# A change to a kernel

A Trainium2 kernel in raw Bass for eight cores. Each change is traced through the code before it is run; then its result is given, and at the end why.

## The inputs

From the reference program:

~~~python
kernel_name = 'mk_adaln_d1_jaxref_r4_1ace7e'
~~~

The reference program's inputs, by name, type and shape, before any split over the cores:

~~~text
L0_attn_hidden_states: float32 [4, 512, 1024]
L0_attn_in_proj_w: float32 [1024, 4096]
L0_attn_conv_w: float32 [2048, 4]
L0_attn_conv_b: float32 [2048]
L0_attn_x_proj_w: float32 [96, 2048]
L0_attn_dt_proj_w: float32 [2048, 64]
L0_attn_dt_bias: float32 [2048]
L0_attn_A_log: float32 [2048, 16]
L0_attn_D_param: float32 [2048]
L0_attn_out_proj_w: float32 [1024, 2048]
L0_attn_dt_ln_w: float32 [64]
L0_attn_B_ln_w: float32 [16]
L0_attn_C_ln_w: float32 [16]
L0_ffn_W_res: float32 [16, 1024]
L0_ffn_W_pre: float32 [4, 1024]
L0_ffn_W_post: float32 [4, 1024]
L0_ffn_H_res_base: float32 [4, 4]
L0_ffn_H_pre_base: float32 [4]
L0_ffn_H_post_base: float32 [4]
L0_ffn_gate: float32 [1]
L0_ffn_W_branch: float32 [256, 256]
L0_c: float32 [4, 1024]
L0_wmod: float32 [1024, 6144]
~~~

## The kernel

This version passes the check below. Parts that the changes do not touch are left out, as marked.

~~~python
from contextlib import ExitStack
import concourse.bass as bass
from concourse import mybir
F32, F32R = mybir.dt.float32, mybir.dt.float32r
ALU = mybir.AluOpType
ACT = mybir.ActivationFunctionType
AX = mybir.AxisListType.X
CORES = 8
P = 128
B, L, H = 4, 512, 1024
DIN, N, K, R = 2048, 16, 4, 64
TM = B * L // CORES
T = 2 * TM
M0 = T - TM
TT, MT = T // P, TM // P
KH, KD = H // P, DIN // P
E = R + 2 * N
S, C = 4, 256
NL = S * S + 2 * S
ITERS, REFRESH, TAU = 50, 16, 0.1
EPS_LN, EPS_RMS, EPS_FFN = 1e-5, 1e-6, 1.1920929e-07
G_MIN = 0.25
A_LEAST = 1e-24
RESET = 1e28
PAIRS, QUADS, QN = KD // 2, N // 4, 4
STEPS = KD * QUADS
PAIR_STEPS = 2 * QUADS
TB, HALF = TM // 32, 64
HR, UR, BR, WR = 16, 4, 4, 5
HEAD = 4
EXTRA = 2
XB = 6
OTHER_MOD = 8
QUARTERS = 4
FIRST_DT, FIRST_BANKS = 8, 4
Z_FIRST, Z_HEAD = 4, 2
DT_STEPS = (2, 3, 5, 6, 8, 9, 11, 12)
Z_STEPS = (1, 4, 7, 10, 14, 16, 18, 20, 23, 26, 28, 31)
MOD_STEPS = (3, 9, 15, 20, 22, 27, 29, 34)
MOD_BANKS = (1, 1, 1, 0, 1, 0, 1, 0)
OUT_STEPS = (41, 43, 44, 46, 47, 49, 50, 52, 53, 55, 56, 58, 62, 63)
DT_LAG, Z_LAG, MOD_LAG = 2, 2, 3
SOFTPLUS_STEP, SILU_STEP = 19, 35
ONE_BANK = 40
GATE_STEPS = (37, 38, 39, 40, 44, 52, 60)
LOAD_LAG = 2
PASSES = ((0, 0), (0, 1), (1, 0))
ON_PE = 3
BALANCE_ASK = 7
class Steps:
    def __init__(self, eng, sem):
        self.eng, self.sem, self.n = eng, sem, 0
    def mark(self, ins):
        ins.then_inc(self.sem, 1)
        self.n += 1
    def link(self, ins):
        self.mark(ins)
        self.eng.wait_ge(self.sem, self.n)
def units(steps, step, first=0):
    return [first + steps.index(step)] if step in steps else []
def dt_units(step):
    return units(DT_STEPS, step, FIRST_DT)
def z_units(step):
    return units(Z_STEPS, step, Z_FIRST)
def part_units(step):
    return units(MOD_STEPS, step)
def sum_units(step):
    return part_units(step - MOD_LAG)
def out_units(step):
    return units(OUT_STEPS, step)
def weight_order():
    order = [("x", kt, 0) for kt in range(KD)] + [("z", kt, 0) for kt in range(Z_FIRST)]
    until = [-1] * len(order)
    for step in range(STEPS):
        here = [("z", kt, 0) for kt in z_units(step)]
        here += [("mod", m, i) for m in part_units(step) for i in range(QUARTERS)]
        here += [("out", kt, 0) for kt in out_units(step)]
        order += here
        until += [step] * len(here)
    order += [("out", kt, 0) for kt in range(len(OUT_STEPS), KD)]
    return order, until
W_ORDER, W_UNTIL = weight_order()
W_AT = {what: i for i, what in enumerate(W_ORDER)}
W_ALL = len(W_ORDER)
W_EARLY = KD + WR
def build(nc, x, ident, carry, c_row, c_cols, w_in, conv_w, conv_b, x_proj, dt_proj, dt_bias, A_log, D_param,
          w_out, ln_w, averages, w_mod_cols, w_mod, W_logits, bases, gate, W_branch, out):
    b_rows = nc.dram_tensor("b_rows", (N, T), F32).ap()
    with ExitStack() as ctx:
        def sb(name, shape):
            return ctx.enter_context(nc.sbuf_tensor(name, shape, F32))
        with ExitStack() as first:
            def part(name, shape):
                return first.enter_context(nc.sbuf_tensor(name, shape, F32R))
            hT_parts = [part(f"hT_part{i}", [P, KH, T]) for i in range(2)]
            pairs = [part(f"w_parts{i}", [P, 2, H]) for i in range(HEAD - 1)]
            part("tmp_place", [P, 8, T])
            part("x_proj_place", [P, KD // 2, TM])
            pairs.append(part(f"w_parts{HEAD - 1}", [P, 2, H]))
            part("xc_place", [P, 4, T])
            pairs += [part(f"w_parts{HEAD + i}", [P, 2, H]) for i in range(EXTRA)]
        u_sb = sb("u_sb", [P, UR, T])
        ring = sb("ring", [P, HR, T])
        bbc = sb("bbc", [P, BR, 2, T])
        tmp = sb("tmp", [P, 8, T])
        z_sb = sb("z_sb", [P, KD, TM])
# ... lines 107 to 134 left out
        ps = [ctx.enter_context(nc.psum_tensor(f"bank{i}", [P, T], F32)) for i in range(6)]
        pair = ctx.enter_context(nc.psum_tensor("bank_pair", [P, 2, T], F32))
        ps += [pair[:, i] for i in range(2)]
        c_ps = pair[:].rearrange("p a t -> p (a t)")
        names = """early_in conv_in later_in dpw_in ffn_in x_in0 x_in1 x_in2 x_in3 modw_in0 modw_in1 modw_in2 modw_in3 w_in0 w_in1 w_in2
            w_in3 w_in4 out_used c_spread silu_c rates gate_exp var_ready rstd_ready xn_done xn_turned hT_done modc_done
            tail_cut x_proj_done tap_done conv_done xc_done ssm_done ssq_done ms_done rstd_rms nrm_done
            b_st c_twice c_turned c_done dt_mm dt_done u_done dt_ready b_in0 b_in1 b_in2 b_in3 da_ready v_ready
            scan_done h_turned sel_done z_mm z_ev mod_mm mod_ev z_silu y_turned gate_done out_mm
            xres_in ga_ready gb_ready var2_ready rstd2_ready h2_done ssq2_done h2_turned h2_ev logit_mm logit_ev ask answer
            pre_diag pre_turned pre_ev branch_mm y_scaled x1_done mix_diag mix_mm out_ready out_st ccb_done
            act_own pool_own dve_own corner_done mask_done skip_done dt_read parts_ready sum_mm hc_ready acc_done y_copied w_high w_split hT_high hT_split""".split()
        s = {n: ctx.enter_context(nc.semaphore(n)) for n in names}
        x4 = ring[:, 0:TT * 2].rearrange("p (q a) t -> p q (a t)", q=TT)
# ... lines 149 to 159 left out
        def quad(step):
            return quads[:, step % (HR // QN)]
        def h_bank(step, half):
            if half and step == STEPS - 1:
                return ps[6]
            return ps[3 if half and step < ONE_BANK else 4]
        def z_bank(kt):
            if kt < Z_FIRST:
                return ps[4 + kt if kt < Z_HEAD else kt - Z_HEAD][:, 0:TM]
            return ps[2][:, 0:TM]
        def zpair(p):
            return z_sb[:, 2 * p:2 * p + 2]
        def y_turned(p, j, tt):
            at = j * TM + tt * P
            return ps[7 - tt if p == PAIRS - 1 else 5][:, at:at + P]
        def wslot(i):
            return wring[:, i % WR]
        def w_slot(kind, at, quarter=0):
            return wslot(W_AT[kind, at, quarter])
        def w_parts(kt):
            return pairs[kt if kt < HEAD + EXTRA else (kt - HEAD - EXTRA) % HEAD]
        x1 = hT[:, 0:4].rearrange("p (q a) t -> p q (a t)", q=MT)
        h2 = hT[:, 4:8].rearrange("p (q a) t -> p q (a t)", q=MT)
# ... lines 183 to 203 left out
        def slot_in(prefix, ring, i):
            return s[f"{prefix}{i % ring}"], 16 * (i // ring + 1)
        c_rep = tmp[R:E, 0]
        c_turned = ps[7][:, 0:4 * 2 * N].rearrange("p (b c) -> p b c", c=2 * N)
        def w_slot_in(kind, at, quarter=0):
            return slot_in("w_in", WR, W_AT[kind, at, quarter])
        @block.sync
        def _(sp):
# ... lines 212 to 216 left out
            def load_mod_cols(k):
                if k >= 4:
                    sp.wait_ge(s["modc_done"], k - 3)
                sp.dma_start(modw[k % 4], w_mod_cols[k]).then_inc(s[f"modw_in{k % 4}"], 16)
            def used(i):
                kind, at, _ = W_ORDER[i]
                return s[{"x": "w_split", "z": "z_mm", "mod": "mod_mm", "out": "out_used"}[kind]], at + 1
            def load_w(i):
                if i >= WR:
                    sp.wait_ge(*used(i - WR))
                kind, at, quarter = W_ORDER[i]
                if kind == "mod":
                    src = w_mod[at, quarter]
                elif kind == "out":
                    src = w_out[at]
                else:
                    src = w_in[at + (KD if kind == "z" else 0)].rearrange("p k c -> p (k c)")
                sem, _ = slot_in("w_in", WR, i)
                sp.dma_start(wslot(i), src).then_inc(sem, 16)
            def load_b(unit):
                if unit >= BR:
                    quad, h = divmod(unit - BR, 2)
                    sp.wait_ge(s["v_ready"], 2 * (2 * quad + 1) + h + 1)
                n = 2 * (unit % (N // 2))
                sem, _ = slot_in("b_in", BR, unit)
                sp.dma_start(bbc[:, unit % BR], b_rows[n:n + 2].partition_broadcast(P)).then_inc(sem, 16)
# ... lines 243 to 272 left out
            for step in range(STEPS):
                if step % 2 and step + 3 < STEPS:
                    for h in range(2):
                        load_b(step + 3 + h)
                while loaded < W_ALL and W_UNTIL[loaded - WR] < step - LOAD_LAG:
                    load_w(loaded)
                    loaded += 1
                if step == ONE_BANK:
                    sp.wait_ge(s["z_mm"], KD)
                    sp.dma_start(x1, x[TT - MT:TT].rearrange("q p h -> p q h")).then_inc(s["xres_in"], 16)
            for i in range(loaded, W_ALL):
                load_w(i)
            sp.wait_ge(s["u_done"], PAIRS)
            for dst, src in [(wbr, W_branch), (wlg, W_logits), (base, bases.partition_broadcast(P))]:
                sp.dma_start(dst, src).then_inc(s["ffn_in"], 16)
# ... lines 288 to 293 left out
        def _(pe):
            def turn_xn(k):
                if k >= 2:
                    pe.wait_ge(s["hT_done"], k - 1)
                for tt in range(TT):
                    if k == 0:
                        pe.wait_ge(s["xn_done"], tt + 1)
                    mm = pe.transpose(ps[4 + k % 2][:, tt * P:(tt + 1) * P], xn[:, tt, k * P:(k + 1) * P], idn[:])
                mm.then_inc(s["xn_turned"], 1)
            def project_x(kt, k):
                if k == 0:
                    pe.wait_ge(s["w_split"], kt + 1)
                    if kt in (HEAD, HEAD + 1):
                        pe.wait_ge(s["hT_done"], kt - HEAD + KH - 1)
                    if kt >= XB:
                        pe.wait_ge(s["conv_done"], kt - XB + 1)
                for a, b in PASSES:
                    mm = pe.matmul(ps[kt % XB][:], w_parts(kt)[:, a, k * P:(k + 1) * P], hT_parts[b][:, k, :],
                                   start=(k == 0 and (a, b) == PASSES[0]), stop=(k == KH - 1 and (a, b) == PASSES[-1]))
                if k == KH - 1:
                    mm.then_inc(s["x_proj_done"], 1)
            def ssm(kt):
                pe.wait_ge(s["xc_done"], kt + 1)
                if kt == 0:
                    pe.wait_ge(s["later_in"], 16 * 5)
                mm = pe.matmul(ps[6][0:E, :], xpw[:, kt, :], xc_sb[:, kt, :], start=(kt == 0), stop=(kt == KD - 1))
                if kt == KD - 1:
                    mm.then_inc(s["ssm_done"], 1)
# ... lines 322 to 334 left out
            for kt in range(HEAD, KD):
                for k in range(KH):
                    project_x(kt, k)
                if kt >= HEAD + 2:
                    ssm(kt - 2)
                else:
                    ssm(2 * (kt - HEAD))
                    ssm(2 * (kt - HEAD) + 1)
            ssm(KD - 2)
            def early_z(kt, lo, hi):
                if lo == 0:
                    pe.wait_ge(*w_slot_in("z", kt))
                    if kt >= Z_HEAD:
                        pe.wait_ge(s["dt_read"], FIRST_BANKS + kt - Z_HEAD + 1)
                    else:
                        pe.wait_ge(s["conv_done"], KD - XB + kt + 1)
                for k in range(lo, hi):
                    mm = pe.matmul(z_bank(kt), w_slot("z", kt)[:, k * P:(k + 1) * P], hT[:, k, M0:T],
                                   start=(k == 0), stop=(k == KH - 1))
                if hi == KH:
                    mm.then_inc(s["z_mm"], 1)
            def dt_product(kt):
                if kt == 0:
                    pe.wait_ge(s["dpw_in"], 16)
                if kt >= FIRST_DT:
                    if kt == FIRST_DT:
                        pe.wait_ge(s["z_ev"], Z_HEAD + 1)
                    pe.wait_ge(s["dt_read"], kt)
                elif kt >= FIRST_BANKS:
                    pe.wait_ge(s["dt_read"], kt - FIRST_BANKS + 1)
                pe.matmul(ps[kt % FIRST_BANKS if kt < FIRST_DT else 0][:], dpw[:, kt * P:(kt + 1) * P], nrm[0:R, :], start=True, stop=True).then_inc(s["dt_mm"], 1)
            early_z(0, 0, 6)
            ssm(KD - 1)
# ... lines 368 to 371 left out
            pe.wait_ge(s["nrm_done"], 1)
            dt_product(0)
            pe.wait_ge(s["c_twice"], 1)
            for tb in range(4):
                mm = pe.transpose(c_turned[:, tb], c_rep[:, tb * P:(tb + 1) * P], idn[R:E, R:E])
            mm.then_inc(s["c_turned"], 1)
            for kt in range(1, FIRST_BANKS):
                dt_product(kt)
            early_z(1, 5, KH)
            for kt in range(FIRST_BANKS, FIRST_DT):
                dt_product(kt)
            for kt in range(Z_HEAD, Z_FIRST):
                early_z(kt, 0, KH)
            def turn_h(step, half):
                if half == 0:
                    pe.wait_ge(s["scan_done"], QN * (step + 1))
                if step == 0:
                    if half:
                        pe.wait_ge(s["dt_read"], FIRST_DT)
                    else:
                        pe.wait_ge(s["z_ev"], 1)
                elif step < ONE_BANK:
                    pe.wait_ge(s["hc_ready"], 2 * step - 1 + half)
                elif not (half and step == STEPS - 1):
                    pe.wait_ge(s["hc_ready"], 2 * step + half)
                bank = h_bank(step, half)
                for h in range(2):
                    both = quad(step)[:, h].rearrange("p t n -> p (t n)")
                    for k in range(2):
                        lo = 2 * M0 + P * (2 * half + k)
                        mm = pe.transpose(bank[:, (2 * h + k) * P:(2 * h + k + 1) * P], both[:, lo:lo + P], idn[:])
                mm.then_inc(s["h_turned"], 1)
            def accumulate(m, tiles):
                p, q = divmod(m, QUADS)
                if m == 0:
                    pe.wait_ge(s["sel_done"], 1)
                    pe.wait_ge(s["z_ev"], Z_HEAD)
                if p and q == 0:
                    pe.wait_ge(s["skip_done"], 2 * p)
                for tt in tiles:
                    pe.wait_ge(s["hc_ready"], 4 * m + 3 + tt)
                    for h in range(2):
                        for k in range(2):
                            mm = pe.matmul(ps[5][HALF * k:HALF * (k + 1), tt * TM:(tt + 1) * TM], selc[:, 2 * q + h, 2 * tt + k, :],
                                           hc[:, m % 2, 4 * tt + 2 * h + k, :], start=(q == 0 and tt == 0 and h == 0), stop=(q == QUADS - 1 and tt == MT - 1 and h == 1))
                    mm.then_inc(s["acc_done"], 1)
            def turn_y(p, tiles):
                for tt in tiles:
                    pe.wait_ge(s["y_copied"], MT * p + tt + 1)
                for tt in tiles:
                    for j in range(2):
                        mm = pe.transpose(y_turned(p, j, tt), ystage[:, tt * TM + j * P:tt * TM + (j + 1) * P], idn[:])
                    mm.then_inc(s["y_turned"], 1)
            def project_z(kt):
                pe.wait_ge(*w_slot_in("z", kt))
                if kt == Z_FIRST:
                    pe.wait_ge(s["dt_read"], FIRST_DT)
                else:
                    pe.wait_ge(s["z_ev"], kt)
                for k in range(KH):
                    mm = pe.matmul(z_bank(kt), w_slot("z", kt)[:, k * P:(k + 1) * P], hT[:, k, M0:T],
                                   start=(k == 0), stop=(k == KH - 1))
                mm.then_inc(s["z_mm"], 1)
            def mod_part(m):
                bank = ps[MOD_BANKS[m]]
                same = [i for i in range(m) if MOD_BANKS[i] == MOD_BANKS[m]]
                if same:
                    pe.wait_ge(s["mod_ev"], same[-1] + 1)
                elif MOD_BANKS[m]:
                    pe.wait_ge(s["ccb_done"], 1)
                    pe.wait_ge(s["z_ev"], Z_FIRST)
                else:
                    pe.wait_ge(s["dt_read"], KD)
                for i in range(QUARTERS):
                    pe.wait_ge(*w_slot_in("mod", m, i))
                for a in range(KH // QUARTERS):
                    for i in range(QUARTERS):
                        k = i * (KH // QUARTERS) + a
                        mm = pe.matmul(bank[32 * i:32 * i + 32, :], ccb[:, k, :], w_slot("mod", m, i)[:, a * 512:(a + 1) * 512],
                                       start=(a == 0), stop=(a == KH // QUARTERS - 1))
                mm.then_inc(s["mod_mm"], 1)
            def mod_sum(m):
                if m == 0:
                    pe.wait_ge(s["corner_done"], 4)
                pe.wait_ge(s["parts_ready"], m + 1)
                pe.matmul(ps[MOD_BANKS[m]][:], corner[:], mod_parts[:], start=True, stop=True).then_inc(s["sum_mm"], 1)
            def project_out(kt, tiles):
                pe.wait_ge(*w_slot_in("out", kt))
                if kt == 0:
                    pe.wait_ge(s["z_ev"], KD)
                    pe.wait_ge(s["mod_ev"], OTHER_MOD)
                    pe.wait_ge(s["hc_ready"], 2 * ONE_BANK)
                for tt in tiles:
                    pe.wait_ge(s["gate_done"], MT * (kt // 2) + tt + 1)
                    for half in range(2):
                        mm = pe.matmul(ps[2 * tt + half][:], z_sb[:, kt, tt * P:(tt + 1) * P],
                                       w_slot("out", kt)[:, half * 512:(half + 1) * 512], start=(kt == 0), stop=(kt == KD - 1))
                        if kt == KD - 1:
                            mm.then_inc(s["out_mm"], 1)
                if MT - 1 in tiles and kt < KD - 1:
                    mm.then_inc(s["out_used"], 1)
            for step in range(STEPS):
                p, at = divmod(step, PAIR_STEPS)
                turn_h(step, 0)
                for kt in z_units(step):
                    project_z(kt)
                turn_h(step, 1)
                if step and step % 2 == 0:
                    accumulate(step // 2 - 1, range(MT))
                if p and at == 1:
                    turn_y(p - 1, range(MT))
                for kt in dt_units(step):
                    dt_product(kt)
                for m in sum_units(step):
                    mod_sum(m)
                for m in part_units(step):
                    mod_part(m)
                for kt in out_units(step):
                    project_out(kt, range(MT))
            accumulate(STEPS // 2 - 1, range(MT))
            for tt in range(MT):
                turn_y(PAIRS - 1, [tt])
            for tt in range(MT):
                for kt in range(len(OUT_STEPS), KD):
                    project_out(kt, [tt])
            pe.wait_ge(s["ffn_in"], 16 * 3)
            for tt in range(MT):
                pe.wait_ge(s["h2_done"], tt + 1)
                for j in range(2):
                    bank = 4 + j
                    if tt == 0:
                        pe.wait_ge(s["skip_done"], 2 * (PAIRS - 1) + 2 * MT)
                    if tt:
                        pe.wait_ge(s["h2_ev"], j + 1)
                    for k in range(4):
                        mm = pe.transpose(ps[bank][:, k * P:(k + 1) * P], h2[:, tt, (4 * j + k) * P:(4 * j + k + 1) * P], idn[:])
                    mm.then_inc(s["h2_turned"], 1)
                for k in range(KH):
                    if k % 4 == 0:
                        pe.wait_ge(s["h2_ev"], 2 * tt + k // 4 + 1)
                    mm = pe.matmul(ps[6 + tt][:, 0:NL], h2T[:, k, tt * P:(tt + 1) * P], wlg[:, k, :],
                                   start=(k == 0), stop=(k == KH - 1))
                mm.then_inc(s["logit_mm"], 1)
            for tt in range(MT):
                pe.wait_ge(s["pre_diag"], tt + 1)
                for b in range(C // P):
                    for j in range(S):
                        mm = pe.matmul(ps[4 + tt][:, b * P:(b + 1) * P], h2[:, tt, j * C + b * P:j * C + (b + 1) * P], diag[:, S * tt + j, :],
# ... lines 520 to 533 left out
        def _(act):
# ... lines 535 to 543 left out
            def high_by_act(kt):
                act.wait_ge(*slot_in("w_in", WR, kt))
                act.activation(w_parts(kt)[:, 0], wslot(kt), ACT.Copy).then_inc(s["w_high"], 1)
            for kt in range(2):
                high_by_act(kt)
            def first_tap(kt):
                act.wait_ge(s["x_proj_done"], kt + 1)
                if kt >= 2:
                    act.wait_ge(s["xc_done"], kt - 1)
                act.activation(cacc[kt % 2], ps[kt % XB][:], ACT.Identity, bias=cb[:, kt:kt + 1], scale=cw[:, kt, K - 1:K]).then_inc(s["tap_done"], 1)
            def silu_x(kt):
                act.wait_ge(s["conv_done"], kt + 1)
                act.activation(xc_sb[:, kt], cacc[kt % 2], ACT.Silu).then_inc(s["xc_done"], 1)
# ... lines 557 to 575 left out
            act.activation(ssq[0:E, :], ssq[0:E, :], ACT.Exp, scale=-0.5).then_inc(s["rstd_rms"], 1)
            act.preload_act_table_set("softplus")
            def first_softplus(kt):
                act.wait_ge(s["dt_mm"], kt + 1)
                act.activation(dt_sb[:, kt], ps[kt % FIRST_BANKS][:], ACT.Softplus, bias=dtb[:, kt:kt + 1]).then_inc(s["dt_read"], 1)
            def take_dt(kt):
                act.wait_ge(s["dt_mm"], kt + 1)
                act.activation(dt_sb[:, kt], ps[0][:], ACT.Identity, bias=dtb[:, kt:kt + 1]).then_inc(s["dt_read"], 1)
            def softplus():
                dts = dt_sb[:, FIRST_DT:KD]
                act.preload_act_table_set("softplus")
                act.wait_ge(s["dt_read"], KD)
                act.activation(dts, dts, ACT.Softplus).then_inc(s["dt_done"], 1)
                act.preload_act_table_set("exp_and_others")
            def silu_z():
                act.preload_act_table_set("silu_and_others")
                act.wait_ge(s["z_ev"], KD)
                act.activation(z_sb[:], z_sb[:], ACT.Silu).then_inc(s["z_silu"], 1)
                act.preload_act_table_set("exp_and_others")
            def copy_z(kt):
                act.wait_ge(s["z_mm"], kt + 1)
                act.activation(z_sb[:, kt], z_bank(kt), ACT.Copy).then_inc(s["z_ev"], 1)
            def take_parts(m):
                act.wait_ge(s["mod_mm"], m + 1)
                if m:
                    act.wait_ge(s["sum_mm"], m)
                act.activation(mod_parts[:], ps[MOD_BANKS[m]][:], ACT.Copy).then_inc(s["parts_ready"], 1)
            def copy_mod(m):
                act.wait_ge(s["sum_mm"], m + 1)
                act.activation(rows[:, m // 2, (m % 2) * 512:(m % 2 + 1) * 512], ps[MOD_BANKS[m]][:], ACT.Identity,
                               bias=1.0 if m // 2 == 2 else 0.0).then_inc(s["mod_ev"], 1)
            def copy_h(step, half):
                act.wait_ge(s["h_turned"], 2 * step + half + 1)
                m, j = divmod(step, 2)
                if m >= 2:
                    act.wait_ge(s["acc_done"], MT * (m - 2) + half + 1)
                act.activation(hc[:, m % 2, 4 * half:4 * half + 4, j * P:(j + 1) * P], h_bank(step, half)[:].rearrange("p (k d) -> p k d", d=P),
                               ACT.Copy).then_inc(s["hc_ready"], 1)
            def copy_y(p, tt):
                act.wait_ge(s["acc_done"], MT * QUADS * (p + 1))
                if p:
                    act.wait_ge(s["y_turned"], MT * p)
                cols = slice(tt * TM, (tt + 1) * TM)
                act.activation(ystage[:, cols], ps[5][:, cols], ACT.Copy).then_inc(s["y_copied"], 1)
            def decay(step, r):
                p, at = divmod(step, PAIR_STEPS)
                q, j = divmod(at, 2)
                i, kt, n = QN * step + r, 2 * p + j, QN * q + r
                if q == 0 and r == 0:
                    act.wait_ge(s["dt_ready"], kt + 1)
                if i == 1:
                    act.wait_ge(s["c_done"], 1)
                if i >= 2:
                    act.wait_ge(s["scan_done"], i - 1)
                act.activation(ps[6 + i % 2][:], dt_sb[:, kt, :], ACT.Exp, scale=alog[:, kt, n:n + 1]).then_inc(s["da_ready"], 1)
            for kt in range(FIRST_DT):
                first_softplus(kt)
            act.preload_act_table_set("exp_and_others")
            for step in range(STEPS):
                p, at = divmod(step, PAIR_STEPS)
                if step == SOFTPLUS_STEP:
                    softplus()
                if step == SILU_STEP:
                    silu_z()
                decay(step, 0)
                if step == 0:
                    copy_z(0)
                    copy_z(1)
                if step > 1:
                    copy_h(step - 2, 1)
                if p and at == 2:
                    for tt in range(MT):
                        copy_y(p - 1, tt)
                for m in part_units(step - MOD_LAG):
                    take_parts(m)
                for kt in dt_units(step - DT_LAG):
                    take_dt(kt)
                decay(step, 1)
                if step == 1:
                    for kt in range(Z_HEAD, Z_FIRST):
                        copy_z(kt)
                for kt in z_units(step - Z_LAG):
                    copy_z(kt)
                for m in sum_units(step - MOD_LAG):
                    copy_mod(m)
                decay(step, 2)
                decay(step, 3)
                if step:
                    copy_h(step - 1, 0)
            copy_h(STEPS - 2, 1)
            for half in range(2):
                copy_h(STEPS - 1, half)
            for tt in range(MT):
                copy_y(PAIRS - 1, tt)
            act.preload_act_table_set("natural_log_exp_and_others")
            for tt in range(MT):
                act.wait_ge(s["var2_ready"], tt + 1)
                own.link(act.activation(sm[:, 1, tt:tt + 1], sm[:, 0, tt:tt + 1], ACT.Ln))
                act.activation(sm[:, 1, tt:tt + 1], sm[:, 1, tt:tt + 1], ACT.Exp, scale=-0.5).then_inc(s["rstd2_ready"], 1)
                act.wait_ge(s["h2_done"], tt + 1)
                if tt:
                    act.wait_ge(s["ssq2_done"], tt)
                act.activation(sq_out, h2[:, tt], ACT.Square, accum_out=Lall[:, tt, NL:NL + 1]).then_inc(s["ssq2_done"], 1)
                for j in range(2):
                    act.wait_ge(s["h2_turned"], 2 * tt + j + 1)
                    act.activation(h2T[:, 4 * j:4 * j + 4, tt * P:(tt + 1) * P], ps[4 + j][:].rearrange("p (k c) -> p k c", c=P), ACT.Copy
                                   ).then_inc(s["h2_ev"], 1)
            requests = [[(rs1, rs0, ACT.Ln, 1.0), (rs1, rs1, ACT.Exp, -0.5)], [(Eb, Pb, ACT.Exp, 1.0)],
                        [(Tb, Kb, ACT.Exp, 1.0)], [(Sb_, Sb_, ACT.Ln, 1.0)],
                        [(Tb, Kb, ACT.Exp, 1.0)], [(Sb_, Sb_, ACT.Ln, 1.0)], [(Kb, Zb, ACT.Exp, 1.0)]]
            requests += [[(lnu, ub, ACT.Ln, 1.0), (lnv, vb, ACT.Ln, 1.0)], [(Kb, Zb, ACT.Exp, 1.0)]] * 3
            first_turn = 6
            def branch():
                for tt in range(MT):
# ... lines 690 to 695 left out
                for tt in range(MT):
# ... lines 697 to 700 left out
                    ins.then_inc(s["y_scaled"], 1)
            for k, request in enumerate(requests):
                act.wait_ge(s["ask"], k + 1)
                for i, (dst, src, func, scale) in enumerate(request):
                    ins = act.activation(dst, src, func, scale=scale)
                    if i < len(request) - 1:
                        own.link(ins)
                    else:
                        ins.then_inc(s["answer"], 1)
                if k == first_turn:
                    branch()
            act.wait_ge(s["ask"], len(requests) + 1)
            for i in range(ON_PE * S):
                act.activation(diag[:, MT * S + i, :], idn[:], ACT.Copy, scale=Hall[:, 1, i:i + 1]).then_inc(s["mix_diag"], 1)
        @block.gpsimd
        def _(pool):
            def split_w(kt):
                pool.wait_ge(s["w_high"], kt + 1)
                pool.tensor_tensor(w_parts(kt)[:, 1], wslot(kt), w_parts(kt)[:, 0].bitcast(F32), ALU.subtract).then_inc(s["w_split"], 1)
# ... lines 720 to 735 left out
            pool.wait_ge(s["c_twice"], 1)
            for step in range(STEPS):
                p, at = divmod(step, PAIR_STEPS)
                q, j = divmod(at, 2)
                u = u_sb[:, (2 * p + j) % UR].rearrange("p (o t) -> p o t", o=1).to_broadcast([P, 2, T])
                if q == 0:
# ... lines 742 to 761 left out
        def _(dve):
            own = Steps(dve, s["dve_own"])
            def ts(out_, in_, a, b_, op0, op1=None):
                return dve.tensor_scalar(out_, in_, a, b_, op0, op1) if op1 is not None else dve.tensor_scalar(out_, in_, a, None, op0)
            def newton(r, v, t):
                own.link(dve.tensor_tensor(t, r, r, ALU.mult))
                own.link(dve.tensor_tensor(t, t, v, ALU.mult))
                own.link(ts(t, t, -0.5, 1.5, ALU.mult, ALU.add))
                own.link(dve.tensor_tensor(r, r, t, ALU.mult))
# ... lines 771 to 792 left out
            def mod_column(k, i):
                if i == 0:
                    dve.wait_ge(s[f"modw_in{k % 4}"], 16 * (k // 4 + 1))
                if k == 0 and i == 0:
                    dve.wait_ge(s["c_spread"], 2)
                else:
                    dve.wait_ge(s["dve_own"], own.n)
                own.mark(dve.scalar_tensor_tensor(junk, modw[k % 4][:, i], 1.0, c_ps, ALU.mult, ALU.mult, accum_out=modc[:, i, k:k + 1]))
                if i == 1:
                    dve.wait_ge(s["dve_own"], own.n)
                    ts(modc[:, 1, k:k + 1], modc[:, 1, k:k + 1], 1.0, None, ALU.add).then_inc(s["modc_done"], 1)
            def high_w(kt):
                dve.wait_ge(*slot_in("w_in", WR, kt))
                if kt == HEAD + EXTRA - 1:
                    dve.wait_ge(s["xn_turned"], KH)
                if kt >= HEAD + EXTRA:
                    dve.wait_ge(s["x_proj_done"], kt - (HEAD + EXTRA if kt < 2 * HEAD + EXTRA else HEAD) + 1)
                dve.tensor_copy(w_parts(kt)[:, 0], wslot(kt)).then_inc(s["w_high"], 1)
            def cut_tail(k):
                dve.wait_ge(s["hT_done"], k + 1)
                ts(hT[:, k, M0 - K + 1:M0], hT[:, k, M0 - K + 1:M0], flags[:, 0:1], None, ALU.mult).then_inc(s["tail_cut"], 1)
                dve.wait_ge(s["tail_cut"], k + 1)
                dve.tensor_copy(hT_parts[0][:, k, :], hT[:, k, :]).then_inc(s["hT_high"], 1)
# ... lines 816 to 831 left out
            for kt in range(KD):
# ... lines 833 to 836 left out
                for q in range(1, K):
                    if q == 1:
                        dve.wait_ge(s["tap_done"], kt + 1)
                    else:
                        dve.wait_ge(s["dve_own"], own.n)
                    ins = dve.scalar_tensor_tensor(cacc[kt % 2][:, q:T], ps[kt % XB][:, 0:T - q], cw[:, kt, K - 1 - q:K - q],
                                                   cacc[kt % 2][:, q:T], ALU.mult, ALU.add)
                    if q < K - 1:
                        own.mark(ins)
                    else:
                        ins.then_inc(s["conv_done"], 1)
            dve.wait_ge(s["rstd_rms"], 1)
            dve.scalar_tensor_tensor(nrm[0:E, :], ps[6][0:E, :], lnw[:], ssq[0:E, :], ALU.mult, ALU.mult).then_inc(s["nrm_done"], 1)
            def make_u(p):
                dve.wait_ge(s["dt_read"], 2 * p + 2)
                if 2 * p >= FIRST_DT:
                    dve.wait_ge(s["dt_done"], 1)
                if p >= UR // 2:
                    dve.wait_ge(s["v_ready"], 2 * PAIR_STEPS * (p - UR // 2 + 1))
                kt = 2 * p
                dve.tensor_tensor(u_sb[:, kt % UR:kt % UR + 2], dt_sb[:, kt:kt + 2], xc_sb[:, kt:kt + 2], ALU.mult).then_inc(s["u_done"], 1)
                dve.wait_ge(s["u_done"], p + 1)
                ts(dt_sb[:, kt:kt + 2, M0:M0 + 1], dt_sb[:, kt:kt + 2, M0:M0 + 1], flags[:, 1:2], None, ALU.add).then_inc(s["dt_ready"], 2)
            def select_c():
                dve.wait_ge(s["c_turned"], 1)
                dve.wait_ge(s["mask_done"], 2)
                c = c_turned[:, :, N:2 * N].rearrange("p b (h e) -> p e h b", e=2)
                own.link(ts(ccm[:], c[:, 0], parity[:, 0:1], None, ALU.mult))
                dve.scalar_tensor_tensor(ccm[:], c[:, 1], parity[:, 1:2], ccm[:], ALU.mult, ALU.add).then_inc(s["c_done"], 1)
                dve.wait_ge(s["c_done"], 1)
                w = ccm[:].rearrange("p h (b o) -> p (h b) o", o=1).to_broadcast([P, 2 * QUADS * 4, HALF])
                m = mask[:].rearrange("p (o t) -> p o t", o=1).to_broadcast([P, 2 * QUADS * 4, HALF])
                dve.tensor_tensor(selc[:].rearrange("p h b t -> p (h b) t"), m, w, ALU.mult).then_inc(s["sel_done"], 1)
            def scan(i):
                if i % 2 == 0:
                    dve.wait_ge(s["v_ready"], i // 2 + 1)
                dve.wait_ge(s["da_ready"], i + 1)
                h = quad(i // QN)[:, i % QN // 2, :, i % 2]
                dve.tensor_tensor_scan(h, ps[6 + i % 2][:], h, 0.0, ALU.mult, ALU.add).then_inc(s["scan_done"], 1)
            def skip(p):
                dve.wait_ge(s["y_turned"], MT * (p + 1))
                for j in range(2):
                    y = xc_sb[:, 2 * p + j, M0:T]
                    dve.scalar_tensor_tensor(y, y, dsc[:, 2 * p + j:2 * p + j + 1], ps[5][:, j * TM:(j + 1) * TM], ALU.mult, ALU.add).then_inc(s["skip_done"], 1)
            def gate_y(p):
                dve.wait_ge(s["z_silu"], 1)
                dve.wait_ge(s["skip_done"], 2 * (p + 1))
                dve.tensor_tensor(zpair(p), xc_sb[:, 2 * p:2 * p + 2, M0:T], zpair(p), ALU.mult).then_inc(s["gate_done"], MT)
            def last_gate(tt):
                p, cols = PAIRS - 1, slice(tt * P, (tt + 1) * P)
                dve.wait_ge(s["y_turned"], MT * p + tt + 1)
                for j in range(2):
                    y = xc_sb[:, 2 * p + j, M0 + tt * P:M0 + (tt + 1) * P]
                    dve.scalar_tensor_tensor(y, y, dsc[:, 2 * p + j:2 * p + j + 1], y_turned(p, j, tt), ALU.mult, ALU.add).then_inc(s["skip_done"], 1)
                dve.wait_ge(s["skip_done"], 2 * p + 2 * (tt + 1))
                zg = zpair(p)[:, :, cols]
                dve.tensor_tensor(zg, xc_sb[:, 2 * p:2 * p + 2, M0 + tt * P:M0 + (tt + 1) * P], zg, ALU.mult).then_inc(s["gate_done"], 1)
            def floor_row(r, sign, part, done):
                g = rows[:, r]
                if part == 0:
                    dve.wait_ge(s["mod_ev"], 2 * r + 2)
                    dve.wait_ge(s["acc_done"], MT * STEPS // 2)
                    own.mark(ts(sign, g, 0.0, 2.0, ALU.is_ge, ALU.mult))
                    return
                dve.wait_ge(s["dve_own"], own.n)
                if part == 1:
                    own.mark(dve.scalar_tensor_tensor(g, g, -1.0, g, ALU.mult, ALU.max))
                elif part == 2:
                    own.mark(ts(g, g, G_MIN, None, ALU.max))
                else:
                    dve.scalar_tensor_tensor(g, sign, -1.0, g, ALU.add, ALU.mult).then_inc(s[done], 1)
            make_u(0)
            make_u(1)
            select_c()
            dve.wait_ge(s["sel_done"], 1)
            for step in range(STEPS):
                p, at = divmod(step, PAIR_STEPS)
                if p and at == 3:
                    skip(p - 1)
                if at == 3 and 1 < p + 1 < PAIRS:
                    make_u(p + 1)
                for r in range(QN):
                    scan(QN * step + r)
                if step in GATE_STEPS:
                    gate_y(GATE_STEPS.index(step))
            for tt in range(MT):
                last_gate(tt)
            for part in range(4):
                floor_row(0, signs[0], part, "ga_ready")
            dve.wait_ge(s["xres_in"], 16)
            dve.wait_ge(s["ga_ready"], 1)
            for tt in range(MT):
                for half in range(2):
                    cols = slice(512 * half, 512 * half + 512)
                    dve.wait_ge(s["out_mm"], 2 * tt + half + 1)
                    own.link(dve.tensor_tensor(prod[:, half], ps[2 * tt + half][:], rows[:, 0, cols], ALU.mult))
                    own.link(dve.tensor_tensor(x1[:, tt, cols], prod[:, half], x1[:, tt, cols], ALU.add))
                    ins = dve.bn_stats(st[:, tt, half, :], x1[:, tt, cols])
                own.link(ins)
                own.link(dve.bn_aggr(mv[:, tt, :], st[:, tt].rearrange("p a b -> p (a b)")))
                ts(sm[:, 0, tt:tt + 1], mv[:, tt, 1:2], EPS_LN, None, ALU.add).then_inc(s["var2_ready"], 1)
                own.mark(dve.scalar_tensor_tensor(h2[:, tt], x1[:, tt], mv[:, tt, 0:1], rows[:, 2], ALU.subtract, ALU.mult))
                dve.wait_ge(s["rstd2_ready"], tt + 1)
                newton(sm[:, 1, tt:tt + 1], sm[:, 0, tt:tt + 1], sm[:, 2, tt:tt + 1])
                dve.scalar_tensor_tensor(h2[:, tt], h2[:, tt], sm[:, 1, tt:tt + 1], rows[:, 1], ALU.mult, ALU.add).then_inc(s["h2_done"], 1)
            for part in range(4):
                floor_row(3, signs[1], part, "gb_ready")
            for tt in range(MT):
                dve.wait_ge(s["logit_mm"], tt + 1)
                own.mark(dve.tensor_copy(Lall[:, tt, 0:NL], ps[6 + tt][:, 0:NL]))
            asked = [0]
            def ask(ins):
                asked[0] += 1
                ins.then_inc(s["ask"], 1)
                dve.wait_ge(s["answer"], asked[0])
            def v4(t):
                return t.rearrange("p (q i j) -> p q i j", i=S, j=S)
            def flat(t):
                return t.rearrange("p (r j) -> p r j", j=S)
            def tt_i(dst, a, v, op):
                w = v.rearrange("p (q o j) -> p q o j", o=1, j=S).to_broadcast([P, v.shape[1] // S, S, S])
                return dve.tensor_tensor(v4(dst), v4(a), w, op)
            def tt_j(dst, a, u, op):
                w = u.rearrange("p (r o) -> p r o", o=1).to_broadcast([P, u.shape[1], S])
                return dve.tensor_tensor(flat(dst), flat(a), w, op)
            def red_j(dst, a, op):
                return dve.tensor_reduce(dst.rearrange("p (r o) -> p r o", o=1), flat(a), AX, op)
            def red_i(dst, a, op):
                return dve.tensor_reduce(flat(dst), a.rearrange("p (q i j) -> p q j i", i=S, j=S), AX, op)
# ... lines 966 to 973 left out
            PL = Lall[:, :, S * S:NL].rearrange("p q (g j) -> p q g j", g=2)
# ... lines 975 to 993 left out
            def halves(t):
                n = t.shape[1] // 2
                return [t[:, 0:n], t[:, n:2 * n]]
            Kh, Th, Sh, uh, vh = [halves(t) for t in (Kb, Tb, Sb_, ub, vb)]
            def balance(last):
                steps = [lambda a: tt_i(Th[a], Kh[a], vh[a], ALU.mult),
                         lambda a: red_j(Sh[a], Th[a], ALU.add),
                         lambda a: dve.reciprocal(uh[a], Sh[a]),
                         lambda a: tt_j(Th[a], Kh[a], uh[a], ALU.mult),
                         lambda a: red_i(Sh[a], Th[a], ALU.add),
                         lambda a: dve.reciprocal(vh[a], Sh[a])]
                for k, step in enumerate(steps):
                    for a in range(2):
                        dve.wait_ge(s["dve_own"], own.n - 1)
                        ins = step(a)
                        if last and k == len(steps) - 1 and a:
                            last(ins)
                        else:
                            own.mark(ins)
            left = ITERS - 1
            for r in range(3):
                turns = left if r == 2 else REFRESH
                left -= turns
                own.link(dve.memset(vb, 1.0))
                for turn in range(turns):
                    balance(ask if turn == turns - 1 else None)
                own.link(tt_j(Zb, Zb, lnu, ALU.add))
                ask(tt_i(Zb, Zb, lnv, ALU.add))
# ... lines 1022 to 1024 left out
            dve.wait_ge(s["x1_done"], MT)
            here = [(0, i) for i in range(S)] + [(1, i) for i in range(ON_PE, S)]
            for j in range(S):
                for tt, i in here:
                    if j:
                        dve.wait_ge(s["dve_own"], own.n - len(here) + 1)
                    m = x1[:, tt, i * C:(i + 1) * C]
                    own.mark(dve.scalar_tensor_tensor(m, gated[tt][:, i, j * C:(j + 1) * C], Hall[:, tt, S * i + j:S * i + j + 1], m, ALU.mult, ALU.add))
# ... lines 1033 to 1036 left out
def kernel(**inputs):
# ... lines 1038 to 1040 left out
    a = {k: np.asarray(v) for k, v in inputs.items()}
    att = {k[len("L0_attn_"):]: v for k, v in a.items() if k.startswith("L0_attn_")}
    ffn = {k[len("L0_ffn_"):]: v for k, v in a.items() if k.startswith("L0_ffn_")}
    def cols(w, k):
        return w.reshape(k, P, *w.shape[1:]).swapaxes(0, 1)
# ... lines 1046 to 1050 left out
    shared = {
# ... lines 1052 to 1063 left out
        "w_mod_cols": w_mod[:, 0:2 * H].reshape(H, 2, KH, P).transpose(2, 3, 1, 0),
        "w_mod": w_mod[:, 2 * H:6 * H].reshape(QUARTERS, KH // QUARTERS, P, OTHER_MOD, 512).transpose(3, 0, 2, 1, 4)
                 .reshape(OTHER_MOD, QUARTERS, P, KH // QUARTERS * 512),
        "W_logits": cols(np.concatenate([ffn["W_res"], ffn["W_pre"], ffn["W_post"]]).T, KH),
# ... lines 1068 to 1074 left out
    for core in range(CORES):
        b, half = divmod(core, halves)
        tokens = att["hidden_states"][b].reshape(halves, TM, H)
        own = {
            "x": np.concatenate([tokens[0], tokens[half]]).reshape(TT, P, H),
            "carry": np.tile(np.array([[1.0, 0.0] if half else [0.0, RESET]], np.float32), (P, 1)),
# ... lines 1081 to 1086 left out
    args = {k[3:]: nc.dram_tensor(k, v.shape, mybir.dt.from_np(v.dtype), kind="ExternalInput").ap() for k, v in maps[0].items()}
    out = nc.dram_tensor("out_y", (MT, P, H), F32, kind="ExternalOutput").ap()
# ... lines 1089 to 1092 left out
~~~

## The check

Each version is built for the chip and then run in the instruction-level simulator with its race detector on. The run must end, and the outputs must be finite and agree with the reference within bounds. A version can fail by a data race, a semaphore race, a deadlock, NaN or inf, wrong values, a read of memory that it has not written, or a refusal by the build. The simulator fills memory that was never written with NaN and refuses most reads of bytes that still belong to an earlier tile. The race detector takes semaphore waits and drains, with what follows from them, as order. Queue order serves between TensorE's matmuls and transposes, except in the row-tile case below; on another engine it does not order a compute instruction's write after an earlier compute instruction's read, whatever the distance. It also counts as data races, when nothing orders them, two engines on one PSUM bank and 32-partition quadrant, reads included; two matmuls from different row tiles of one tiling mode into one bank and quadrant; and two Pool instructions in which different Q7 cores both read or both write the same 16 partitions, the cores being counted from each operand's start partition. A wait on an engine's compute instruction covers its earlier compute instructions. Most reads of SBUF or PSUM bytes last written under another tensor's name are refused, padding included.

## Change 1, to the kernel above

~~~diff
--- before.py
+++ after.py
@@ -34,15 +34,16 @@
 QUARTERS = 4
 FIRST_DT, FIRST_BANKS = 8, 4
 Z_FIRST, Z_HEAD = 4, 2
-DT_STEPS = (2, 3, 5, 6, 8, 9, 11, 12)
-Z_STEPS = (1, 4, 7, 10, 14, 16, 18, 20, 23, 26, 28, 31)
-MOD_STEPS = (3, 9, 15, 20, 22, 27, 29, 34)
-MOD_BANKS = (1, 1, 1, 0, 1, 0, 1, 0)
-OUT_STEPS = (41, 43, 44, 46, 47, 49, 50, 52, 53, 55, 56, 58, 62, 63)
-DT_LAG, Z_LAG, MOD_LAG = 2, 2, 3
+DT_AT = tuple(4 * i + 7 for i in range(KD - FIRST_DT))
+Z_AT = ((0, 2), (4, 8), (10, 14), (16, 20), (22, 26), (28, 32), (34, 38), (40, 43), (46, 47), (50, 52), (56, 58), (62, 64))
+PART_AT = (6, 18, 30, 39, 48, 51, 60, 63)
+SUM_AT = (12, 24, 36, 42, 54, 55, 66, 67)
+MOD_BANKS = (1, 1, 1, 0, 1, 0, 0, 1)
+OUT_AT = tuple(sorted([*range(76, 120, 2), 83, 99])) + (122, 123, 124, 126)
+DT_LAG, Z_LAG, MOD_LAG = 2, 2, 2
 SOFTPLUS_STEP, SILU_STEP = 19, 35
-ONE_BANK = 40
-GATE_STEPS = (37, 38, 39, 40, 44, 52, 60)
+ONE_BANK = 36
+GATE_STEPS = (36, 37, 38, 39, 44, 52, 60)
 LOAD_LAG = 2
 PASSES = ((0, 0), (0, 1), (1, 0))
 ON_PE = 3
@@ -56,30 +57,25 @@
     def link(self, ins):
         self.mark(ins)
         self.eng.wait_ge(self.sem, self.n)
-def units(steps, step, first=0):
-    return [first + steps.index(step)] if step in steps else []
-def dt_units(step):
-    return units(DT_STEPS, step, FIRST_DT)
-def z_units(step):
-    return units(Z_STEPS, step, Z_FIRST)
-def part_units(step):
-    return units(MOD_STEPS, step)
-def sum_units(step):
-    return part_units(step - MOD_LAG)
-def out_units(step):
-    return units(OUT_STEPS, step)
+def placed(table, place):
+    return [table.index(place)] if place in table else []
+def in_step(table, step):
+    return [i for i, place in enumerate(table) if place // 2 == step]
 def weight_order():
-    order = [("x", kt, 0) for kt in range(KD)] + [("z", kt, 0) for kt in range(Z_FIRST)]
-    until = [-1] * len(order)
-    for step in range(STEPS):
-        here = [("z", kt, 0) for kt in z_units(step)]
-        here += [("mod", m, i) for m in part_units(step) for i in range(QUARTERS)]
-        here += [("out", kt, 0) for kt in out_units(step)]
-        order += here
-        until += [step] * len(here)
-    order += [("out", kt, 0) for kt in range(len(OUT_STEPS), KD)]
-    return order, until
-W_ORDER, W_UNTIL = weight_order()
+    order = [(2 * place, "z", Z_FIRST + i, 0) for i, (place, _) in enumerate(Z_AT)]
+    order += [(2 * place, "mod", m, i) for m, place in enumerate(PART_AT) for i in range(QUARTERS)]
+    order += [(2 * place, "out", kt, 0) for kt, place in enumerate(OUT_AT[::MT])]
+    order = [what[1:] for what in sorted(order)]
+    order = [("x", kt, 0) for kt in range(KD)] + [("z", kt, 0) for kt in range(Z_FIRST)] + order
+    return order + [("out", kt, 0) for kt in range(len(OUT_AT) // MT, KD)]
+def last_use(kind, i, quarter):
+    if kind == "mod":
+        return PART_AT[i] // 2
+    if kind == "out":
+        return OUT_AT[MT * i + MT - 1] // 2 if MT * i < len(OUT_AT) else STEPS
+    return Z_AT[i - Z_FIRST][1] // 2 if kind == "z" and i >= Z_FIRST else -1
+W_ORDER = weight_order()
+W_UNTIL = [last_use(*what) for what in W_ORDER]
 W_AT = {what: i for i, what in enumerate(W_ORDER)}
 W_ALL = len(W_ORDER)
 W_EARLY = KD + WR
@@ -422,16 +418,18 @@
                     for j in range(2):
                         mm = pe.transpose(y_turned(p, j, tt), ystage[:, tt * TM + j * P:tt * TM + (j + 1) * P], idn[:])
                     mm.then_inc(s["y_turned"], 1)
-            def project_z(kt):
-                pe.wait_ge(*w_slot_in("z", kt))
-                if kt == Z_FIRST:
-                    pe.wait_ge(s["dt_read"], FIRST_DT)
-                else:
-                    pe.wait_ge(s["z_ev"], kt)
-                for k in range(KH):
+            def project_z(kt, part):
+                if part == 0:
+                    pe.wait_ge(*w_slot_in("z", kt))
+                    if kt == Z_FIRST:
+                        pe.wait_ge(s["dt_read"], FIRST_DT)
+                    else:
+                        pe.wait_ge(s["z_ev"], kt)
+                for k in range(4 * part, 4 * part + 4):
                     mm = pe.matmul(z_bank(kt), w_slot("z", kt)[:, k * P:(k + 1) * P], hT[:, k, M0:T],
                                    start=(k == 0), stop=(k == KH - 1))
-                mm.then_inc(s["z_mm"], 1)
+                if part:
+                    mm.then_inc(s["z_mm"], 1)
             def mod_part(m):
                 bank = ps[MOD_BANKS[m]]
                 same = [i for i in range(m) if MOD_BANKS[i] == MOD_BANKS[m]]
@@ -457,7 +455,7 @@
                 pe.matmul(ps[MOD_BANKS[m]][:], corner[:], mod_parts[:], start=True, stop=True).then_inc(s["sum_mm"], 1)
             def project_out(kt, tiles):
                 pe.wait_ge(*w_slot_in("out", kt))
-                if kt == 0:
+                if kt == 0 and 0 in tiles:
                     pe.wait_ge(s["z_ev"], KD)
                     pe.wait_ge(s["mod_ev"], OTHER_MOD)
                     pe.wait_ge(s["hc_ready"], 2 * ONE_BANK)
@@ -472,27 +470,29 @@
                     mm.then_inc(s["out_used"], 1)
             for step in range(STEPS):
                 p, at = divmod(step, PAIR_STEPS)
-                turn_h(step, 0)
-                for kt in z_units(step):
-                    project_z(kt)
-                turn_h(step, 1)
-                if step and step % 2 == 0:
-                    accumulate(step // 2 - 1, range(MT))
-                if p and at == 1:
-                    turn_y(p - 1, range(MT))
-                for kt in dt_units(step):
-                    dt_product(kt)
-                for m in sum_units(step):
-                    mod_sum(m)
-                for m in part_units(step):
-                    mod_part(m)
-                for kt in out_units(step):
-                    project_out(kt, range(MT))
+                for half in range(2):
+                    turn_h(step, half)
+                    if half and step and step % 2 == 0:
+                        accumulate(step // 2 - 1, range(MT))
+                    if half and p and at == 1:
+                        turn_y(p - 1, range(MT))
+                    place = 2 * step + half
+                    for part in range(2):
+                        for i in placed([z[part] for z in Z_AT], place):
+                            project_z(Z_FIRST + i, part)
+                    for i in placed(DT_AT, place):
+                        dt_product(FIRST_DT + i)
+                    for m in placed(SUM_AT, place):
+                        mod_sum(m)
+                    for m in placed(PART_AT, place):
+                        mod_part(m)
+                    for i in placed(OUT_AT, place):
+                        project_out(i // MT, [i % MT])
             accumulate(STEPS // 2 - 1, range(MT))
             for tt in range(MT):
                 turn_y(PAIRS - 1, [tt])
             for tt in range(MT):
-                for kt in range(len(OUT_STEPS), KD):
+                for kt in range(len(OUT_AT) // MT, KD):
                     project_out(kt, [tt])
             pe.wait_ge(s["ffn_in"], 16 * 3)
             for tt in range(MT):
@@ -633,10 +633,6 @@
             act.preload_act_table_set("exp_and_others")
             for step in range(STEPS):
                 p, at = divmod(step, PAIR_STEPS)
-                if step == SOFTPLUS_STEP:
-                    softplus()
-                if step == SILU_STEP:
-                    silu_z()
                 decay(step, 0)
                 if step == 0:
                     copy_z(0)
@@ -646,22 +642,26 @@
                 if p and at == 2:
                     for tt in range(MT):
                         copy_y(p - 1, tt)
-                for m in part_units(step - MOD_LAG):
+                for m in in_step(PART_AT, step - MOD_LAG):
                     take_parts(m)
-                for kt in dt_units(step - DT_LAG):
-                    take_dt(kt)
+                for i in in_step(DT_AT, step - DT_LAG):
+                    take_dt(FIRST_DT + i)
                 decay(step, 1)
                 if step == 1:
                     for kt in range(Z_HEAD, Z_FIRST):
                         copy_z(kt)
-                for kt in z_units(step - Z_LAG):
-                    copy_z(kt)
-                for m in sum_units(step - MOD_LAG):
+                for i in in_step([z[1] for z in Z_AT], step - Z_LAG):
+                    copy_z(Z_FIRST + i)
+                for m in in_step(SUM_AT, step - MOD_LAG):
                     copy_mod(m)
                 decay(step, 2)
                 decay(step, 3)
                 if step:
                     copy_h(step - 1, 0)
+                if step == SOFTPLUS_STEP:
+                    softplus()
+                if step == SILU_STEP:
+                    silu_z()
             copy_h(STEPS - 2, 1)
             for half in range(2):
                 copy_h(STEPS - 1, half)
@@ -913,7 +913,7 @@
                 p, at = divmod(step, PAIR_STEPS)
                 if p and at == 3:
                     skip(p - 1)
-                if at == 3 and 1 < p + 1 < PAIRS:
+                if at == 4 and 1 < p + 1 < PAIRS:
                     make_u(p + 1)
                 for r in range(QN):
                     scan(QN * step + r)
~~~

### Trace

1. The diff, hunk by hunk.
 - Constants: step tables become place tables, where a place is 2*step+half. `DT_AT` = 7, 11, …, 35. `Z_AT` gives two places per z tile. `PART_AT` and `SUM_AT` are separate. `MOD_BANKS` ends in 0, 0, 1. `MOD_LAG` goes from 3 to 2, `ONE_BANK` from 40 to 36, and the first four `GATE_STEPS` become 36 to 39.
 - Helpers and `weight_order`: order of the `wring` slots and `W_UNTIL`.
 - `project_z`: two parts of four matmuls into `ps[2]`; `z_mm` after part 1.
 - `project_out`: the first waits only when kt is 0 and tile 0 is named.
 - PE main loop: work placed after each half of `turn_h`.
 - ACT loop: `take_parts`, `take_dt`, `copy_z`, `copy_mod` follow the new tables; `softplus` and `silu_z` move to the end of their steps.
 - DVE: `make_u(p + 1)` moves from `at == 3` to `at == 4`.

2. The dt path. Does `dt_product` on `ps[0]` meet a live z tile? kt=8 runs at place 7 (PE step 3) and waits `z_ev` >= 3, so `copy_z(2)` has emptied `ps[0]`, and `dt_read` >= 8. `take_dt(8)` is in ACT step 5. kt=9 at place 11 (step 5) waits `dt_read` >= 9. ACT reaches that after `decay(5,0)` and `copy_h(3,1)`, which need only PE work of step 3. kt=15 sits at place 35 (step 17), taken in ACT step 19, and `softplus()` now stands at the end of step 19, after it. Its wait on `dt_read` >= 16 is met by the same queue.

3. `make_u` one step later. For p=3 it runs in step 28 and makes pair 4, wanting `dt_done` from ACT step 19. For p=1 it runs in step 12 and makes pair 2, wanting `dt_read` >= 6 and `v_ready` >= 16, which pool gives by the end of step 7. Pair 2 is needed by the decays of step 16. This closes.

4. The z path. Can a half-done group in `ps[2]` be disturbed? Between its parts PE runs dt on bank 0, mod on banks 0 and 1, h transposes on banks 3 and 4, and y on bank 5; decays use 6 and 7. Nothing else uses bank 2 until out tile 1 at place 78. Can the waits cross? kt=5 part 0 at place 4 (step 2) wants `z_ev` >= 5, from `copy_z(4)` in ACT step 3. That follows `decay(3,1)`, i=13, which wants `scan_done` >= 12. PE in step 2 has already passed `turn_h(2,0)`, so 12 scans are done. The middle trip, kt=10 at place 34 (step 17), wants ACT step 18, with the same margin: `decay(18,1)`, i=73, wants 72 scans, which `turn_h(17,0)` has awaited. The last, kt=15 at place 62 (step 31), wants `copy_z(14)` in ACT step 31 (58//2+2). `copy_z(15)` lies in step 34, before `silu_z` at the end of step 35. No cycle here.

5. The mod path: what must each `take_parts` wait for? It waits `act.wait_ge(s["mod_mm"], m + 1)` and, `if m`, `act.wait_ge(s["sum_mm"], m)`. It runs in ACT step PART//2+2, between `decay(step, 0)` and `decay(step, 1)`.
 - m=0: part step 3, take 5, sum step 6, copy 8.
 - m=1: part step 9 (wants `mod_ev` 1), take 11, sum step 12, copy 14.
 - m=2: part step 15, take 17, sum step 18, copy 20.
 - m=3: part place 39, step 19, bank 0, wants `dt_read` 16; take 21 wants `sum_mm` 3, met in PE step 18. Sum place 42, PE step 21, wants `parts_ready` 4.
 - m=4: part place 48, step 24; take 26 wants `sum_mm` 4, met in step 21. Sum place 54, which is PE step 27, half 0.
 - m=5: part place 51, step 25, bank 0, wants `mod_ev` 4 from ACT step 23. Take is in ACT step 25+2 = 27 and wants `sum_mm` >= 5, that is `mod_sum(4)`.

6. So ACT step 27 wants PE's place 54. Can PE reach place 54 while ACT stands there? PE's step 27 begins with `turn_h(27, 0)`, whose first line is `pe.wait_ge(s["scan_done"], QN * (step + 1))`, that is 4*28 = 112. `mod_sum(4)` follows it in PE's program. The 112th scan is i=111, and `scan(i)` waits `da_ready` >= i+1, so 112. `da_ready` is raised only by `decay`, on ACT, once per i.

7. Where is ACT in that count? Before `take_parts(5)` it has issued the decays of steps 0 to 26 (108) and `decay(27,0)`: 109. The loop `for m in in_step(PART_AT, step - MOD_LAG): take_parts(m)` precedes `decay(step, 1)`. So `da_ready` stops at 109, DVE can finish `scan(108)` and blocks at `scan(109)` on 110, and `scan_done` stops at 109, below 112. PE stays in `turn_h(27,0)` with `sum_mm` at 4. ACT wants 5.

8. Could anything else raise `sum_mm`? Only `mod_sum` does, in PE order, and m=4 appears once, at place 54. Could ACT run `decay(27,1)` past the blocked wait? The wait is in ACT's own program, and the Trainium skill states that the ScalarE queue is strict FIFO. The cycle ACT → PE → DVE → ACT is therefore closed on every schedule.

9. The same shape returns later: m=7 has part place 63 (step 31), so its take is in ACT step 33 and wants `sum_mm` 7. `mod_sum(6)` is at place 66, PE step 33, after `turn_h(33,0)`, which wants 136 scans. The run never gets that far.

10. The remaining places, briefly. `OUT_AT` has 28 entries, so 14 kt of two tiles, with kt0 tile 0 at 76 and tile 1 at 78; tile 0's waits (`z_ev`, `mod_ev` 8, `hc_ready` 72) precede both in PE order. At step 36 `turn_h` goes to `ps[4]` alone, with 72 awaited, matching `ONE_BANK`. `GATE_STEPS` 36 to 39 come after `silu_z` of ACT step 35. Weight slots are still guarded by `used(i - WR)`; several loader lines are left out, but they do not touch the cycle above.

11. Weighing: steps 2 to 4 and 10 show no unordered access before step 27. The one fault met is the circular wait of steps 6 to 8, certain and independent of timing. The forecast is that the run stops in scan step 27 with ACT on `sum_mm`, PE on `scan_done` and DVE on `da_ready`.

Verdict before the run: it deadlocks (chance of passing: 3 in 100).

### Result

The version deadlocked.

~~~text
DeadlockException: Deadlock detected!
simulate(): machine quiescent with 10 timeline(s) still parked — deadlock:
  Core 0: ACT waits for PE, PE waits for DVE, DVE waits for ACT.
  Core 0: ACT is stuck at I-3110 (Activation, kernel.py:602): sum_mm (Sem196) is 4 and must be >= 5. PE I-1601 (Matmult, kernel.py:455) would add 1, but comes 5 instructions after I-1595, where PE is stuck; 3 more instructions would add to it.
  Core 0: PE is stuck at I-1595 (EventSemaphore, just before kernel.py:398): scan_done (Sem153) is 109 and must be >= 112. DVE I-4778 (TensorScalarPtr, kernel.py:875) would add 1, but DVE is stuck at it; 146 more instructions would add to it.
  Core 0: DVE is stuck at I-4778 (TensorScalarPtr, kernel.py:875): da_ready (Sem151) is 109 and must be >= 110. ACT I-3112 (Activation, kernel.py:630) would add 1, but comes 1 instruction after I-3110, where ACT is stuck; 146 more instructions would add to it.
  Core 0: PL is stuck at I-4002 (EventSemaphore, just before kernel.py:748): h_turned (Sem154) is 54 and must be >= 56. PE I-1599 (Matmult, kernel.py:398) would add 1, but comes 4 instructions after I-1595, where PE is stuck; 73 more instructions would add 
~~~

## Trying a fix

Steps 5 to 7 of the trace found this fault: `sum_mm` 4 below 5 is ACT's `take_parts(5)`, `scan_done` 109 below 112 is PE's `turn_h(27, 0)`, and `da_ready` 109 below 110 is DVE's `scan(109)`. Step 9 names the same slip at m=7. `MOD_LAG = 3` moves both takes past their sums.

~~~diff
--- before.py
+++ after.py
@@ -41,5 +41,5 @@
 MOD_BANKS = (1, 1, 1, 0, 1, 0, 0, 1)
 OUT_AT = tuple(sorted([*range(76, 120, 2), 83, 99])) + (122, 123, 124, 126)
-DT_LAG, Z_LAG, MOD_LAG = 2, 2, 2
+DT_LAG, Z_LAG, MOD_LAG = 2, 2, 3
 SOFTPLUS_STEP, SILU_STEP = 19, 35
 ONE_BANK = 36
~~~

`take_parts(5)` moves to ACT step 28 and `take_parts(7)` to 34, after all decays that PE steps 27 and 33 need. The new risk is sums 3, 5 and 7 waiting for ACT one step ahead, which needs only turns already made. Copies move to steps 9, 15, 21, 24, 30 and 36; the tightest reader, place 60, has already awaited the decays of step 30. The main doubt is a fault in later output places or the left-out pool code. Chance of passing: 85 in 100.

The patched version passed the check.

The run confirms that `MOD_LAG = 3` removes the ring, and all later places now complete; the patched version was not run on a chip. It cures the fault, since the takes themselves move, and gives up the shorter lag, so takes and copies come a step later. By the code, earlier entries 4 and 6 in `SUM_AT` would also open the ring; this was not run. The forecast calls place 60 "the tightest reader"; places 18 and 30 also read a copy of their own step.

## Why change 1 failed

The rule: an engine may not wait for a count whose producer stands behind a wait for that engine's own later work. It comes from `take_parts` standing before `decay(step, 1)` while `mod_sum` stands after `turn_h` in PE's program. Before the change one table and one lag placed both, and the part steps lay at least 2 apart, so `mod_sum(m - 1)` came at least 2 steps before take m. A chip would hang too: these are real semaphore waits, and the Trainium skill calls the ScalarE queue strict FIFO (not run).

The trace in hindsight. The forecast was right, and steps 5 to 8 decided it. Step 9's second fault follows from the code: `take_parts(7)` in step 33 wants `sum_mm` 7, while place 66 lies behind 136 scans and ACT has issued 133 decays. No run reached it. The patched version lacks it: that take is in step 34 and the sum it waits for, `mod_sum(6)`, in step 33. Step 10 leaned in part on left-out loader lines, marked as such; the failing run never reached its places, and the patched version ran through them and passed.

To carry over. When a schedule table is split or a lag is changed, compare the place of each wait with the place of the instruction that makes its count, here take `m` with sum `m - 1`. A producer placed behind a wait that needs the consumer's own later work closes a cycle.
